# Parallel causal attention and gated feed-forward block with a shared layer norm

A Trainium2 kernel in raw Bass, and a series of changes to it. Each change is traced through the code, then its result is given.

The first phase walks eight chunks of 512 tokens: it normalises `x`, transposes it, runs the gate, up and down products and the Q projection, and stores normalised input, Q and the feed-forward base to DRAM. The second phase walks 64 batch-heads of eight query tiles, forming K and V pieces, causal scores, softmax, weights times V and the output projection added into `y`. Matrix products use a high and a low part of each operand with three terms. TensorE fills PSUM, ScalarE and VectorE evacuate the high and low parts, Pool (GpSimd) splits operands, and SP issues the DMAs. The second phase's SBUF tensors reuse the bytes of the closed stack `a`, so only semaphores and each engine's program order keep new writes behind old reads.

## The inputs

The reference program's inputs, by name, type and shape:

~~~text
L0_attn_x: float32 [4, 1024, 256]
L0_attn_Wq: float32 [256, 2048]
L0_attn_bq: float32 [2048]
L0_attn_Wk: float32 [256, 2048]
L0_attn_bk: float32 [2048]
L0_attn_Wv: float32 [256, 2048]
L0_attn_bv: float32 [2048]
L0_attn_Wo: float32 [2048, 256]
L0_attn_bo: float32 [256]
L0_ffn_w_gate: float32 [1024, 256]
L0_ffn_w_up: float32 [1024, 256]
L0_ffn_w_down: float32 [256, 1024]
~~~

## The kernel

This version passes the check below. Parts that the changes do not touch are left out, as marked.

~~~python
from contextlib import ExitStack
import numpy as np
import concourse.bass as bass
from concourse import mybir
F32 = mybir.dt.float32
F32R = mybir.dt.float32r
ALU = mybir.AluOpType
ACT = mybir.ActivationFunctionType
AX_X = mybir.AxisListType.X
P = 128
B, T, D = 4, 1024, 256
NH, DH = 16, 128
HD = NH * DH
HID = 1024
KT = D // P
BANK = 512
EPS = 1e-5
SCALE = float(np.float32(1.0) / np.sqrt(np.float32(DH)))
MASKED = -1e30
CH = 512
NC = B * T // CH
CT = CH // P
NT = B * T // P
HT = HID // P
NHD = B * NH
NI = T // P
NG = NHD * NI
VT = BANK // P
NV = NI // VT
NY = NI // 2
QTOK = T // NH
RQ = T // QTOK
QH = CH // QTOK
QB = NC * RQ
T_LAG = 2
PV_AT = {7: (0, 0, 1), 8: (0, 1, 4), 11: (1, 0, 2), 12: (1, 2, 4), 13: (1, 4, 8)}
LAST = NG + NI - 1
HILO = ((0, 0), (0, 1), (1, 0))
T_BANKS = [sum((j + 4) // 4 for j in range(i + 1)) for i in range(NI)]
def t_banks_through(g):
    return T_BANKS[-1] * (g // NI) + T_BANKS[g % NI] if g >= 0 else 0
def pv_parts(g):
    n, i = divmod(g, NI)
    return [(n - back, *PV_AT[i + back * NI]) for back in (1, 0) if i + back * NI in PV_AT and 0 <= n - back < NHD]
def pv_count(n, step):
    return n * len(PV_AT) + sum(at <= step for at in PV_AT)
def pv_chunk(n, kc):
    return pv_count(n, max(at for at, part in PV_AT.items() if part[0] == kc))
def pv_key_tile(n, kt):
    return pv_count(n, max(at for at, (_, k0, k1) in PV_AT.items() if k0 <= kt < k1))
def chunks_done(g):
    return [(n, kc) for n, kc, _, k1 in pv_parts(g) if k1 == VT * (kc + 1)]
def weight_slots(i, bank):
    tiles = list(range(VT * bank, min(VT * (bank + 1), i + 1)))
    return tiles[::-1] if bank else tiles
def score_cols(i):
    L = (i + 1) * P
    c0 = 0 if L <= BANK else BANK - L // 2
    return c0, c0 + L
E, L = 0, 1
K_AT = [((0, E), (1, E)), ((1, E), (2, E))]
V_AT = ((3, E), (4, L), (6, E), (7, E))
Y_AT = ((2, L), (3, L), (7, E), (8, E))
Y_LAST = (7, L)
# ... lines 65 to 68 left out
    def put(what, j, start, places):
        for m, (i, where) in enumerate(places):
            (early, late)[where][start + i].append((what, j, m))
# ... lines 72 to 101 left out
def attention_ffn_block(nc, x, Wq, bq, Wk, bk, Wv, bv, Wo, bo, w_gate, w_up, w_down, out):
# ... lines 103 to 114 left out
    xnT_dram = nc.dram_tensor("xnT_dram", [B, 2, P, KT, T], F32, kind="Internal").ap()
    q_dram = nc.dram_tensor("q_dram", [NHD, P, RQ, QTOK], F32, kind="Internal").ap()
    base_dram = nc.dram_tensor("base_dram", [B * T, D], F32, kind="Internal").ap()
# ... lines 118 to 125 left out
    with ctx:
        def sb(name, shape, dt, where=ctx):
            return where.enter_context(nc.sbuf_tensor(name, shape, dt))
        def sb2(name, shape, where=ctx):
            return [sb(f"{name}_{part}", shape, F32R, where) for part in ("hi", "lo")]
        def sem(name):
            return ctx.enter_context(nc.semaphore(name))
        ident = sb("ident", [P, P], F32)
        mask = sb("mask", [P, P], F32)
        bias_rows = sb("bias_rows", [3 * NH, P], F32)
        bias = sb("bias", [P, 3 * NH], F32)
        bqs_sb = sb("bqs_sb", [P, RQ], F32)
        bq_sb, bk_sb, bv_sb = (bias[:, j * NH:(j + 1) * NH] for j in range(3))
        a = ExitStack()
        raw_w = sb("raw_w", [P, 3 * KT * HID], F32, a)
        sil = sb("sil", [P, 2, CH], F32, a)
        y_stage = sb("y_stage", [P, 2, 2, D], F32, a)
        wgT = sb2("wgT", [P, KT, HID], a)
        wuT = sb2("wuT", [P, KT, HID], a)
        xnT_a = sb2("xnT_a", [P, 2, KT, CH], a)
        wdT = sb2("wdT", [P, HT, D], a)
        x_sb = sb("x_sb", [P, NT, D], F32, a)
        hid = sb2("hid", [P, HT, CH], a)
        wq = sb2("wq", [P, KT, HD], a)
        xn_sb = sb("xn_sb", [P, CT, D], F32, a)
        bo_sb = sb("bo_sb", [P, D], F32, a)
        stats = sb("stats", [P, CT, 6], F32, a)
        mean_var = sb("mean_var", [P, NT, 2], F32, a)
        var_eps = sb("var_eps", [P, NT], F32, a)
        std = sb("std", [P, NT], F32, a)
        rstd = sb("rstd", [P, NT], F32, a)
        newton = sb("newton", [P, NT], F32, a)
        a.close()
        wg_raw = raw_w[:, 0:KT * HID].rearrange("p (n d) -> p n d", d=D)
        wu_raw = raw_w[:, KT * HID:2 * KT * HID].rearrange("p (n d) -> p n d", d=D)
        wd_raw = raw_w[:, 2 * KT * HID:3 * KT * HID].rearrange("p (n h) -> p n h", h=HID)
        wq_raw = raw_w[:, 0:KT * HD].rearrange("p (k n) -> p k n", k=KT)
        q_stage = raw_w[:, 0:2 * 2 * CH].rearrange("p (b h c r) -> p b h c r", b=2, h=QH, c=2)
        v = sb2("v", [P, 2, NI, 2 * DH])
        xnT = sb2("xnT", [P, KT, T])
        wk_raw = sb("wk_raw", [P, 2, KT, DH], F32)
        wk = sb2("wk", [P, 2, KT, DH])
        wv_raw = sb("wv_raw", [P, KT, 2 * DH], F32)
        wv = sb2("wv", [P, KT, 2 * DH])
        q_raw = sb("q_raw", [P, 2, RQ, QTOK], F32)
        q = sb2("q", [P, 2, BANK])
        wo_raw = sb("wo_raw", [P, 2, D], F32)
        wo = sb2("wo", [P, 2, D])
        k = sb2("k", [P, 2, T])
        prob = sb("prob", [P, 3, T], F32)
        pT_full = sb2("pT_full", [P, VT, BANK])
        pT_diag = sb2("pT_diag", [P, VT * (VT + 1), P])
        oT_even = sb2("oT_even", [P, T])
        oT_odd = sb2("oT_odd", [P, BANK])
        y = sb("y", [P, NI, D], F32)
        neg_max = sb("neg_max", [P, 4], F32)
        row_sum = sb("row_sum", [P, 4], F32)
        inv_sum = sb("inv_sum", [P, 4], F32)
        def pb(name, cols):
            return ctx.enter_context(nc.psum_tensor(name, [P, cols], F32))
        s_ps = [pb("s_ps0", 2 * BANK), pb("s_ps1", 2 * BANK)]
        t_ps = [pb("t_ps0", BANK), pb("t_ps1", BANK)]
        o_ps = pb("o_ps", BANK)
        m_ps = pb("m_ps", BANK)
        s_x = [sem(f"s_x{n}") for n in range(NC)]
        s_wg, s_wu = ([sem(f"s_{w}{half}") for half in range(2)] for w in ("wg", "wu"))
        s_wd, s_wqraw = sem("s_wd"), sem("s_wqraw")
        s_bias, s_bo = sem("s_bias"), sem("s_bo")
        s_xst = [sem("s_xst0"), sem("s_xst1")]
        s_yst = [sem("s_yst0"), sem("s_yst1")]
        s_qst = [sem("s_qst0"), sem("s_qst1")]
        s_qload = [sem("s_qload0"), sem("s_qload1")]
        s_xload = [sem("s_xload_hi"), sem("s_xload_lo")]
        s_wkraw = [sem("s_wkraw0"), sem("s_wkraw1")]
        s_wvraw, s_woraw = sem("s_wvraw"), sem("s_woraw")
        s_base = [sem(f"s_base{j}") for j in range(NY)]
        s_out = [sem(f"s_out{j}") for j in range(NY)]
        s_const, s_biasT, s_bcol, s_bqs = sem("s_const"), sem("s_biasT"), sem("s_bcol"), sem("s_bqs")
        s_stat = sem("s_stat")
        s_veps = sem("s_veps")
        s_std = sem("s_std")
        s_xn = sem("s_xn")
        s_ta = sem("s_ta")
        s_tahi = sem("s_tahi")
        s_talo = sem("s_talo")
        s_gate, s_up = sem("s_gate"), sem("s_up")
        s_silu, s_h = sem("s_silu"), sem("s_h")
        s_hidhi, s_hid = sem("s_hidhi"), sem("s_hid")
        s_xbo = sem("s_xbo")
        s_down = sem("s_down")
        s_ffn = sem("s_ffn")
        s_wqhi, s_wq = sem("s_wqhi"), sem("s_wq")
        s_qk = sem("s_qk")
# ... lines 219 to 233 left out
        def piece_ps(piece):
            where = bank_of[piece]
            return m_ps[:, :] if where == "m" else s_ps[where][:, BANK:2 * BANK]
        a_first = [("wg", 0, 0), ("wg", 1, 0), ("x", 0, 0), ("x", 0, 1), ("wu", 0, 0), ("wu", 1, 0)]
        a_after = {(0, 0): [("wg", 0, 1), ("wg", 1, 1)], (0, 1): [("wu", 0, 1), ("wu", 1, 1)],
                   (0, 2): [("wd", 0), ("wd", 1)], (0, 4): [("wd", 2), ("wd", 3)]}
        for c in range(NC - 1):
            a_after[c, 3] = [("x", c + 1, kt) for kt in range(KT)]
        a_banks = a_first + [b for key in sorted(a_after) for b in a_after[key]]
        a_bank_no = {b: j for j, b in enumerate(a_banks)}
        A_WIDE = 8
        BIAS_AT, WQ_AT = 5, 6
        def q_ps(cb):
            return t_ps[cb % 2][:, :]
        def a_ps(j):
            return (t_ps[0], t_ps[1], o_ps, m_ps)[j % 4] if j < A_WIDE else t_ps[j % 2]
        def a_copied_before(j):
            return j - 3 if j < A_WIDE else j - 1
        def a_dst(b, part):
            if b[0] == "x":
                return xnT_a[part][:, b[1] % 2, b[2], :]
            if b[0] == "wd":
                return wdT[part][:, 2 * b[1]:2 * b[1] + 2, :].rearrange("p n d -> p (n d)")
            _, kt, half = b
            return (wgT if b[0] == "wg" else wuT)[part][:, kt, half * BANK:(half + 1) * BANK]
        def pT_written(t, i, bank):
            if bank:
                i -= VT
                return t["diag"][:, (VT - 1) * (VT + 1) - VT * i - i:(VT - 1) * (VT + 1) + i + 1:VT + 2, :]
            if i >= VT:
                return t["full"][:, :, (i - VT) * P:(i - VT + 1) * P]
            return t["diag"][:, 1 + i:1 + i + VT * i + i + 1:VT + 1, :]
        def pT_read(t, kc, kt):
            if kt < VT * kc:
                return t["full"][:, kt, :]
            k = kt - VT * kc
            first = (VT - 1 - k) * (VT + 1) if kc else k * (VT + 1) + 1 + k
            return t["diag"][:, first:first + VT - k, :].rearrange("p n t -> p (n t)")
        def t_ps_used(tb, i, bank):
            cols = len(weight_slots(i, bank)) * P
            return t_ps[tb % 2][:, 0:cols].rearrange("p (n t) -> p n t", t=P)
        pT = [{"full": pT_full[part], "diag": pT_diag[part]} for part in range(2)]
        def o_slot(n, kc):
            pair = n // 2
            if n % 2 == 0:
                freed_by = ("y", pair - 1, 2 * kc + 1)
                dst = [t[:, kc * BANK:(kc + 1) * BANK] for t in oT_even]
            else:
                freed_by = ("y", pair, 1) if kc else ("y", pair - 1, 3)
                dst = [t[:, :] for t in oT_odd]
            return dst, (freed_by if freed_by[1] >= 0 else None)
        std_groups = [(0, 1), (1, 2), (2, NC)]
        block = ctx.enter_context(nc.Block())
        @block.sync
        def _(eng):
            def load_x(c):
                eng.dma_start(x_sb[:, c * CT:(c + 1) * CT, :], x_rows[:, c * CT:(c + 1) * CT, :]).then_inc(s_x[c], 16)
            def load_half(raw, w, half, done):
                n = slice(half * HT // 2, (half + 1) * HT // 2)
                eng.dma_start(raw[:, n, :], w.rearrange("(n p) d -> p n d", p=P)[:, n, :]).then_inc(done[half], 16)
# ... lines 294 to 301 left out
            eng.dma_start(bo_sb[:, :], bo.partition_broadcast(P)).then_inc(s_bo, 16)
            for c in range(2, NC):
                load_x(c)
            def store_xnT(c):
                eng.wait_ge(s_talo, a_bank_no[("x", c, KT - 1)] + 1)
                b, half = divmod(c, T // CH)
                for part in range(2):
                    eng.dma_start(xnT_dram[b, part][:, :, half * CH:(half + 1) * CH],
                                  xnT_a[part][:, c % 2, :, :].bitcast(F32)).then_inc(s_xst[c % 2], 16)
            def store_base(c):
                for d in range(2):
                    eng.wait_ge(s_ffn, 2 * c + d + 1)
                    t0 = c * CT + 2 * d
                    eng.dma_start(base_rows[:, t0:t0 + 2, :], y_stage[:, d, :, :]).then_inc(s_yst[d], 16)
            def store_q(c):
                for c2 in range(RQ // 2):
                    u = c * RQ // 2 + c2
                    eng.wait_ge(s_qout, 2 * u + 2)
                    dst = q_dram[QH * c:QH * (c + 1), :, 2 * c2:2 * c2 + 2, :]
                    eng.dma_start(dst.rearrange("h p c r -> p h c r"), q_stage[:, u % 2]).then_inc(s_qst[u % 2], 16)
            store_xnT(0)
            eng.wait_ge(s_ta, a_bank_no[("wu", KT - 1, 1)] + 1)
            eng.dma_start(wq_raw, Wq_rows).then_inc(s_wqraw, 16)
            for c in range(NC):
                if c + 1 < NC:
                    store_xnT(c + 1)
                if c == NC - 1:
                    break
                store_q(c)
                store_base(c)
            def load_xnT(b):
                for part in range(2):
                    eng.dma_start(xnT[part][:, :, :].bitcast(F32), xnT_dram[b, part]).then_inc(s_xload[part], 16)
            def load_wk(n):
                h = n % NH
                if n >= 2:
                    eng.wait_ge(s_split, split_no[("Wk", n - 2)] + 1)
                eng.dma_start(wk_raw[:, n % 2, :, :], Wk_rows[:, :, h * DH:(h + 1) * DH]).then_inc(s_wkraw[n % 2], 16)
            def load_wv(pair):
                h = 2 * pair % NH
                if pair >= 1:
                    eng.wait_ge(s_split, split_no[("Wv", pair - 1)] + 1)
                eng.dma_start(wv_raw[:, :, :], Wv_rows[:, :, h * DH:(h + 2) * DH]).then_inc(s_wvraw, 16)
            def load_wo(pair):
                h = 2 * pair % NH
                if pair >= 1:
                    eng.wait_ge(s_split, split_no[("Wo", pair - 1)] + 1)
                eng.dma_start(wo_raw[:, :, :], Wo_rows[:, h:h + 2, :]).then_inc(s_woraw, 16)
            def load_base(b, j):
                if b >= 1:
                    eng.wait_ge(s_out[j], 16 * b)
                t0 = b * NI + 2 * j
                eng.dma_start(y[:, 2 * j:2 * j + 2, :], base_rows[:, t0:t0 + 2, :]).then_inc(s_base[j], 16)
            def store_out(b, j):
                eng.wait_ge(s_pout, out_count[("y", (b + 1) * NH // 2 - 1, j)])
                t0 = b * NI + 2 * j
                eng.dma_start(out_rows[:, t0:t0 + 2, :], y[:, 2 * j:2 * j + 2, :]).then_inc(s_out[j], 16)
            def load_q(n):
                if n >= 2:
                    eng.wait_ge(s_q, 2 * (n - 1))
                eng.dma_start(q_raw[:, n % 2], q_dram[n]).then_inc(s_qload[n % 2], 16)
            eng.wait_ge(s_up, NC * HT)
            for slot in range(2):
                eng.wait_ge(s_xst[slot], 32 * (NC // 2))
            load_xnT(0)
            load_wk(0)
            load_wv(0)
            store_q(NC - 1)
            eng.wait_ge(s_qout, QB)
            for slot in range(2):
                eng.wait_ge(s_qst[slot], 4 * QB)
            load_q(0)
            load_q(1)
            load_wk(1)
            store_base(NC - 1)
            load_wo(0)
            for slot in range(2):
                eng.wait_ge(s_yst[slot], 16 * NC)
            for j in range(NY):
                load_base(0, j)
            for n in range(NHD):
                b = n // NH
                if n + 2 < NHD:
                    load_wk(n + 2)
                if n % 2 == 0 and n // 2 + 1 < NHD // 2:
                    load_wv(n // 2 + 1)
                if n % 2 == 0 and n:
                    load_wo(n // 2)
                if n % NH == 0 and n:
                    for j in range(NY):
                        store_out(b - 1, j)
                        load_base(b, j)
                if n % NH == NH - 2 and b + 1 < B:
                    eng.wait_ge(s_fill, piece_no[("K", n + 1, 1)] + 1)
                    load_xnT(b + 1)
                if n + 2 < NHD:
                    load_q(n + 2)
            for j in range(NY):
                store_out(B - 1, j)
            for j in range(NY):
                eng.wait_ge(s_out[j], 16 * B)
        @block.gpsimd
        def _(eng):
            eng.memset(ident[:, :], 0.0).then_inc(s_const, 1)
            eng.memset(mask[:, :], 0.0).then_inc(s_const, 1)
            eng.wait_ge(s_const, 2)
            eng.affine_select(out=ident[:, :], in_=ident[:, :], compare_op=ALU.not_equal, fill=1.0,
                              base=0, pattern=[[-1, P]], channel_multiplier=1).then_inc(s_const, 1)
            eng.affine_select(out=mask[:, :], in_=mask[:, :], compare_op=ALU.is_ge, fill=MASKED,
                              base=0, pattern=[[-1, P]], channel_multiplier=1).then_inc(s_const, 1)
            count = {}
            def split(dst, src, sem_hi, sem_lo, index):
                count[id(sem_hi)] = count.get(id(sem_hi), 0) + 1
                eng.tensor_scalar(index(dst[0]), src, 1.0, 1.0, ALU.mult, ALU.mult).then_inc(sem_hi, 1)
                eng.wait_ge(sem_hi, count[id(sem_hi)])
                eng.tensor_tensor(index(dst[1]), src, index(dst[0]), ALU.subtract).then_inc(sem_lo, 1)
            for c in range(NC):
                for ht in range(HT):
                    u = c * HT + ht
# ... lines 421 to 429 left out
                    split(hid, sil[:, u % 2, :], s_hidhi, s_hid, lambda t: t[:, ht, :])
            eng.wait_ge(s_up, NC * HT)
            def split_weight(which):
                what, j = which
# ... lines 434 to 443 left out
                else:
                    eng.wait_ge(s_woraw, 16 * (j + 1))
                    if j:
                        eng.wait_ge(s_fill, piece_no[("y", j - 1, NY - 1)] + 1)
                    split(wo, wo_raw[:, :, :], s_splithi, s_split, lambda t: t[:, :, :])
            def split_q(n, half):
                if half == 0:
                    eng.wait_ge(s_qload[n % 2], 16 * (n // 2 + 1))
                if n:
                    eng.wait_ge(s_qk, NI * (n - 1) + 4 * (half + 1))
                rows = slice(half * QTOK // 2, (half + 1) * QTOK // 2)
                split(q, q_raw[:, n % 2, :, rows].rearrange("p c r -> p r c"), s_qhi, s_q,
                      lambda t: t[:, half, :].rearrange("p (r c) -> p r c", c=RQ))
# ... lines 457 to 475 left out
        def _(eng):
            def roots(j):
                t0, t1 = std_groups[j][0] * CT, std_groups[j][1] * CT
                eng.wait_ge(s_veps, j + 1)
                eng.activation(std[:, t0:t1], var_eps[:, t0:t1], ACT.Sqrt).then_inc(s_std, 1)
            def part_hi(b):
                j = a_bank_no[b]
                eng.wait_ge(s_ta, j + 1)
                if b[0] == "x" and b[1] >= 2:
                    eng.wait_ge(s_up, (b[1] - 1) * HT)
                    eng.wait_ge(s_xst[b[1] % 2], 32 * (b[1] // 2))
                eng.activation(a_dst(b, 0), a_ps(j)[:, :], ACT.Copy).then_inc(s_tahi, 1)
            def bias_columns():
                eng.wait_ge(s_biasT, 1)
                eng.activation(bias[:, :], o_ps[:, 0:3 * NH], ACT.Copy).then_inc(s_bcol, 1)
                eng.wait_ge(s_bcol, 1)
                eng.activation(bqs_sb[:, :], bq_sb, ACT.Copy, scale=SCALE).then_inc(s_bqs, 1)
            def wq_hi():
                eng.wait_ge(s_wqraw, 16)
                for kt in range(KT):
                    eng.activation(wq[0][:, kt, :], wq_raw[:, kt, :], ACT.Copy, scale=SCALE).then_inc(s_wqhi, 1)
            def q_hi(c):
                if c == 0:
                    eng.wait_ge(s_bqs, 1)
                for cb in range(RQ):
                    j = c * RQ + cb
                    u = j // 2
                    eng.wait_ge(s_qfill, j + 1)
                    if u >= 2 and cb % 2 == 0:
                        eng.wait_ge(s_qst[u % 2], 16 * (u // 2))
                    eng.activation(q_stage[:, u % 2, :, cb % 2, :], q_ps(cb).rearrange("p (h r) -> p h r", h=QH),
                                   ACT.Identity, bias=bqs_sb[:, cb:cb + 1]).then_inc(s_qout, 1)
            roots(0)
            for b in a_first:
                part_hi(b)
            for c in range(NC):
                for ht in range(HT):
                    u = c * HT + ht
                    eng.wait_ge(s_gate, u + 1)
                    if u >= 2:
                        eng.wait_ge(s_hid, u - 1)
                    eng.activation(sil[:, u % 2, :], s_ps[u % 2][:, 0:CH], ACT.Silu).then_inc(s_silu, 1)
                    if ht == 1 and c + 1 < len(std_groups):
                        roots(c + 1)
                    for b in a_after.get((c, ht), []):
                        part_hi(b)
                    if c == 0 and ht == BIAS_AT:
                        bias_columns()
                    if c == 0 and ht == WQ_AT:
                        wq_hi()
                q_hi(c)
            eng.wait_ge(s_hid, NC * HT)
            def piece_out(piece):
                what, j, m = piece
                ps = piece_ps(piece)
                if what == "y":
                    return
                eng.wait_ge(s_fill, piece_no[piece] + 1)
                if what == "K":
                    if j >= 2 and m == 0:
                        eng.wait_ge(s_qk, NI * (j - 1))
                    h = j % NH
                    eng.activation(k[0][:, j % 2, m * BANK:(m + 1) * BANK], ps, ACT.Identity,
                                   bias=bk_sb[:, h:h + 1]).then_inc(s_fillhi, 1)
                elif what == "V":
                    if j == 0 and m == 0:
                        for slot in range(2):
                            eng.wait_ge(s_yst[slot], 16 * NC)
                    if j >= 2:
                        eng.wait_ge(s_pv, pv_key_tile(2 * j - 3, 2 * m + 1))
                    eng.activation(v[0][:, j % 2, 2 * m:2 * m + 2, :].rearrange("p n d -> p (n d)"), ps,
                                   ACT.Copy).then_inc(s_fillhi, 1)
            for piece in before:
                piece_out(piece)
            for g in range(LAST + 1):
                j = g - 1
                if 0 <= j < NG:
                    L = (j % NI + 1) * P
                    eng.wait_ge(s_max, j + 1)
                    if j >= 3:
                        eng.wait_ge(s_t, t_banks_through(j - 3))
                    c0, c1 = score_cols(j % NI)
                    eng.activation(prob[:, j % 3, 0:L], s_ps[j % 2][:, c0:c1], ACT.Exp,
                                   bias=neg_max[:, j % 4:j % 4 + 1],
                                   accum_out=row_sum[:, j % 4:j % 4 + 1]).then_inc(s_exp, 1)
                for piece in early[g]:
                    piece_out(piece)
                for n, kc in chunks_done(g):
                    eng.wait_ge(s_pv, pv_chunk(n, kc))
                    dst, freed_by = o_slot(n, kc)
                    if freed_by:
                        eng.wait_ge(s_fill, piece_no[freed_by] + 1)
                    h = n % NH
                    eng.activation(dst[0], o_ps[:, :], ACT.Identity, bias=bv_sb[:, h:h + 1]).then_inc(s_ohi, 1)
                for piece in late[g]:
                    piece_out(piece)
                j = g - T_LAG
                if 0 <= j < NG:
                    n, i = divmod(j, NI)
                    if n and i % VT == 0:
                        eng.wait_ge(s_pv, pv_chunk(n - 1, i // VT))
                    for bank in range(i // VT + 1):
                        tb = t_banks_through(j - 1) + bank
                        eng.wait_ge(s_t, tb + 1)
                        eng.activation(pT_written(pT[0], i, bank), t_ps_used(tb, i, bank), ACT.Copy)\
                           .then_inc(s_thi, 1)
        @block.vector
        def _(eng):
            chain = [0]
            def link(ins):
                chain[0] += 1
                ins.then_inc(s_stat, 1)
                eng.wait_ge(s_stat, chain[0])
            def statistics(c):
                eng.wait_ge(s_x[c], 16)
                for t in range(CT):
                    ins = eng.bn_stats(stats[:, t, :], x_sb[:, c * CT + t, :])
                link(ins)
                for t in range(CT):
                    ins = eng.bn_aggr(mean_var[:, c * CT + t, :], stats[:, t, :])
                link(ins)
            def plus_eps(j):
                t0, t1 = std_groups[j][0] * CT, std_groups[j][1] * CT
                eng.tensor_scalar(var_eps[:, t0:t1], mean_var[:, t0:t1, 1], EPS, None, ALU.add).then_inc(s_veps, 1)
            def inverse_std(j):
                t0, t1 = std_groups[j][0] * CT, std_groups[j][1] * CT
                r, w, s = rstd[:, t0:t1], newton[:, t0:t1], var_eps[:, t0:t1]
                eng.wait_ge(s_veps, j + 1)
                eng.wait_ge(s_std, j + 1)
                link(eng.reciprocal(r, std[:, t0:t1]))
                link(eng.tensor_tensor(w, r, r, ALU.mult))
                link(eng.tensor_tensor(w, w, s, ALU.mult))
                link(eng.tensor_scalar(w, w, -0.5, 1.5, ALU.mult, ALU.add))
                link(eng.tensor_tensor(r, r, w, ALU.mult))
            def normed(c):
                if c:
                    eng.wait_ge(s_ta, a_bank_no[("x", c - 1, KT - 1)] + 1)
                for j in range(CT):
                    t = c * CT + j
                    ins = eng.tensor_scalar(xn_sb[:, j, :], x_sb[:, t, :], mean_var[:, t, 0:1], rstd[:, t:t + 1],
                                            ALU.subtract, ALU.mult)
                ins.then_inc(s_xn, 1)
            def part_lo(b):
                j = a_bank_no[b]
                eng.wait_ge(s_tahi, j + 1)
                eng.tensor_tensor(a_dst(b, 1), a_ps(j)[:, :], a_dst(b, 0), ALU.subtract).then_inc(s_talo, 1)
            def base_out(c):
                eng.wait_ge(s_xbo, c + 1)
                for d in range(2):
                    eng.wait_ge(s_down, 2 * c + d + 1)
                    if c:
                        eng.wait_ge(s_yst[d], 16 * c)
                    t0 = c * CT + 2 * d
                    eng.tensor_tensor(y_stage[:, d, :, :].rearrange("p n d -> p (n d)"), (o_ps, m_ps)[d][:, :],
                                      x_sb[:, t0:t0 + 2, :].rearrange("p n d -> p (n d)"), ALU.add).then_inc(s_ffn, 1)
            def wq_lo():
                for kt in range(KT):
                    eng.wait_ge(s_wqhi, kt + 1)
                    eng.scalar_tensor_tensor(out=wq[1][:, kt, :], in0=wq_raw[:, kt, :], scalar=SCALE,
                                             in1=wq[0][:, kt, :], op0=ALU.mult, op1=ALU.subtract).then_inc(s_wq, 1)
            statistics(0)
            plus_eps(0)
            inverse_std(0)
            normed(0)
            for b in a_first:
                part_lo(b)
            for c in range(NC):
                for ht in range(HT):
                    u = c * HT + ht
                    if c == 0 and ht == 1:
                        statistics(1)
                        plus_eps(1)
                    if c == 0 and ht >= 3:
                        statistics(ht - 1)
                    if c == 1 and ht == 0:
                        statistics(NC - 1)
                        plus_eps(2)
                    eng.wait_ge(s_up, u + 1)
                    eng.wait_ge(s_silu, u + 1)
                    eng.tensor_tensor(sil[:, u % 2, :], sil[:, u % 2, :], s_ps[u % 2][:, CH:2 * CH], ALU.mult)\
                       .then_inc(s_h, 1)
                    if ht == 1 and c + 1 < len(std_groups):
                        inverse_std(c + 1)
                    if ht == 2 and c + 1 < NC:
                        normed(c + 1)
                    for b in a_after.get((c, ht), []):
                        part_lo(b)
                    if c == 0 and ht == WQ_AT:
                        wq_lo()
                base_out(c)
            eng.wait_ge(s_bcol, 1)
            eng.wait_ge(s_const, 4)
            eng.wait_ge(s_hid, NC * HT)
            def piece_out(piece):
                what, j, m = piece
                ps = piece_ps(piece)
                if what == "y":
                    b, pair = divmod(j, NH // 2)
                    eng.wait_ge(s_fill, piece_no[piece] + 1)
                    if pair == 0:
                        eng.wait_ge(s_base[m], 16 * (b + 1))
                    if pair:
                        eng.wait_ge(s_pout, out_count[("y", j - 1, m)])
                    rows = y[:, 2 * m:2 * m + 2, :].rearrange("p n d -> p (n d)")
                    eng.tensor_tensor(rows, ps, rows, ALU.add).then_inc(s_pout, 1)
                    return
                eng.wait_ge(s_fillhi, hi_count[piece])
                if what == "K":
                    h, cols = j % NH, slice(m * BANK, (m + 1) * BANK)
                    eng.scalar_tensor_tensor(out=k[1][:, j % 2, cols], in0=ps, scalar=bk_sb[:, h:h + 1],
                                             in1=k[0][:, j % 2, cols], op0=ALU.add, op1=ALU.subtract)\
                       .then_inc(s_pout, 1)
                else:
                    hi, lo = (t[:, j % 2, 2 * m:2 * m + 2, :].rearrange("p n d -> p (n d)") for t in v)
                    eng.tensor_tensor(lo, ps, hi, ALU.subtract).then_inc(s_pout, 1)
            for piece in before:
                piece_out(piece)
            for g in range(LAST + 1):
                if g < NG:
                    eng.wait_ge(s_qk, g + 1)
                    c0, c1 = score_cols(g % NI)
                    diagonal = s_ps[g % 2][:, c1 - P:c1]
                    eng.tensor_tensor(diagonal, diagonal, mask[:, :], ALU.add).then_inc(s_masked, 1)
                    eng.wait_ge(s_masked, g + 1)
                    eng.tensor_reduce(neg_max[:, g % 4:g % 4 + 1], s_ps[g % 2][:, c0:c1], AX_X, ALU.max,
                                      negate=True).then_inc(s_max, 1)
                for piece in early[g]:
                    piece_out(piece)
                if 1 <= g <= NG:
                    j = g - 1
                    eng.wait_ge(s_exp, j + 1)
                    if j >= 4:
                        eng.wait_ge(s_norm, j - 3)
# ... lines 709 to 718 left out
                if 0 <= j < NG:
                    n, i = divmod(j, NI)
                    for bank in range(i // VT + 1):
                        tb = t_banks_through(j - 1) + bank
                        eng.wait_ge(s_thi, tb + 1)
                        hi, lo = (pT_written(t, i, bank) for t in pT)
                        eng.tensor_tensor(lo, t_ps_used(tb, i, bank), hi, ALU.subtract).then_inc(s_tlo, 1)
        @block.tensor
        def _(eng):
            def product(dst, terms):
                for j, (sta, mov) in enumerate(terms):
                    for s, m in HILO:
                        ins = eng.matmul(dst, sta[s], mov[m], start=(j == 0 and (s, m) == HILO[0]),
                                         stop=(j == len(terms) - 1 and (s, m) == HILO[-1]))
                return ins
            def parts(t, index):
                return [index(t[0]), index(t[1])]
# ... lines 736 to 770 left out
            def down(c):
# ... lines 772 to 774 left out
                for d in range(2):
                    if c:
                        eng.wait_ge(s_ffn, 2 * (c - 1) + d + 1)
                    for t2 in range(2):
                        t = 2 * d + t2
# ... lines 780 to 783 left out
            def transpose_bias():
                eng.wait_ge(s_bias, 48)
                eng.wait_ge(s_talo, A_WIDE)
                eng.transpose(o_ps[:, 0:3 * NH], bias_rows[:, :], ident[0:3 * NH, 0:3 * NH]).then_inc(s_biasT, 1)
            def project_q(c):
                if c == 0:
                    eng.wait_ge(s_wq, KT)
                if c + 1 < NC:
                    eng.wait_ge(s_talo, a_bank_no[("x", c + 1, KT - 1)] + 1)
                for cb in range(RQ):
                    j = c * RQ + cb
                    if j >= 2:
                        eng.wait_ge(s_qout, j - 1)
                    terms = [(parts(wq, lambda t: t[:, kt, cb * P:(cb + 1) * P]),
                              parts(xnT_a, lambda t: t[:, c % 2, kt, :])) for kt in range(KT)]
                    product(q_ps(cb), terms).then_inc(s_qfill, 1)
            for b in a_first:
                transposes(b)
            for c in range(NC):
                for ht in range(HT):
                    gate_up(c, ht)
# ... lines 805 to 809 left out
                if c == 0:
                    eng.wait_ge(s_bcol, 1)
                down(c)
            eng.wait_ge(s_h, NC * HT)
            def issue_piece(piece):
                what, j, m = piece
# ... lines 816 to 818 left out
                elif bank_of[piece] == "m":
                    eng.wait_ge(s_ffn, 2 * NC)
                if what == "y":
                    if m == 0:
# ... lines 823 to 825 left out
                    for t2 in range(2):
                        even = parts(oT_even, lambda t: t[:, (2 * m + t2) * P:(2 * m + t2 + 1) * P])
                        odd = parts(oT_odd, lambda t: t[:, (m % 2 * 2 + t2) * P:(m % 2 * 2 + t2 + 1) * P])
                        terms = [(o, parts(wo, lambda t: t[:, hh, :])) for hh, o in enumerate((even, odd))]
                        ins = product(ps[:, t2 * D:(t2 + 1) * D], terms)
                    ins.then_inc(s_fill, 1)
# ... lines 832 to 835 left out
                        eng.wait_ge(s_xload[part], 16 * (j * heads_per // NH + 1))
                if what == "K":
                    if m == 0:
                        eng.wait_ge(s_split, split_no[("Wk", j)] + 1)
                    terms = [(parts(wk, lambda t: t[:, j % 2, kt, :]),
                              parts(xnT, lambda t: t[:, kt, m * BANK:(m + 1) * BANK])) for kt in range(KT)]
                    ins = product(ps, terms)
                else:
                    if m == 0:
                        eng.wait_ge(s_split, split_no[("Wv", j)] + 1)
                    for t2 in range(2):
                        st = 2 * m + t2
                        terms = [(parts(xnT, lambda t: t[:, kt, st * P:(st + 1) * P]),
                                  parts(wv, lambda t: t[:, kt, :])) for kt in range(KT)]
                        ins = product(ps[:, t2 * 2 * DH:(t2 + 1) * 2 * DH], terms)
                ins.then_inc(s_fill, 1)
            def scores(g):
                n, i = divmod(g, NI)
                if i == 0:
                    eng.wait_ge(s_pout, out_count[("K", n, 1)])
                if i % 4 == 0:
                    eng.wait_ge(s_q, 2 * n + i // 4 + 1)
                if g >= 2:
                    eng.wait_ge(s_exp, g - 1)
                if i in (4, 5):
                    for piece in [p for s in range(i - 4, 4, 2) for p in early[n * NI + s]]:
                        eng.wait_ge(s_pout, out_count[piece])
                c0, c1 = score_cols(i)
                qi = parts(q, lambda t: t[:, i // 4, (i % 4) * P:(i % 4 + 1) * P])
                for p0, p1 in ((c0, min(c1, BANK)), (BANK, c1)):
                    if p0 < p1:
                        ki = parts(k, lambda t: t[:, n % 2, p0 - c0:p1 - c0])
                        ins = product(s_ps[g % 2][:, p0:p1], [(qi, ki)])
                ins.then_inc(s_qk, 1)
            def transpose_weights(g):
                i = g % NI
                eng.wait_ge(s_norm, g + 1)
                for bank in range(i // VT + 1):
                    tb = t_banks_through(g - 1) + bank
                    if tb >= 2:
                        eng.wait_ge(s_tlo, tb - 1)
                    for slot, kt in enumerate(weight_slots(i, bank)):
                        ins = eng.transpose(t_ps[tb % 2][:, slot * P:(slot + 1) * P],
                                            prob[:, g % 3, kt * P:(kt + 1) * P], ident[:, :])
                    ins.then_inc(s_t, 1)
            def weights_times_v(n, kc, k0, k1):
                last = VT * (kc + 1) - 1
                if k0 == 0:
                    eng.wait_ge(s_tlo, t_banks_through(n * NI + last))
                    if n % 2 == 0 and kc == 0:
                        eng.wait_ge(s_pout, out_count[("V", n // 2, 3)])
                    if n or kc:
                        eng.wait_ge(s_olo, n * NV + kc)
                for kt in range(k0, k1):
                    c0 = max(0, kt - VT * kc) * P
                    vi = parts(v, lambda t: t[:, n // 2 % 2, kt, (n % 2) * DH:(n % 2 + 1) * DH])
                    pi = [pT_read(t, kc, kt) for t in pT]
                    for s, m in HILO:
                        ins = eng.matmul(o_ps[:, c0:BANK], vi[s], pi[m], start=(kt == 0 and (s, m) == HILO[0]),
                                         stop=(kt == last and (s, m) == HILO[-1]))
                ins.then_inc(s_pv, 1)
            for piece in before:
                issue_piece(piece)
            for g in range(LAST + 1):
                if g < NG:
                    scores(g)
                for piece in early[g]:
                    issue_piece(piece)
                for part in pv_parts(g):
                    weights_times_v(*part)
                for piece in late[g]:
                    issue_piece(piece)
                if 0 <= g - T_LAG < NG:
                    transpose_weights(g - T_LAG)
_INS = ["L0_attn_x", "L0_attn_Wq", "L0_attn_bq", "L0_attn_Wk", "L0_attn_bk", "L0_attn_Wv", "L0_attn_bv",
        "L0_attn_Wo", "L0_attn_bo", "L0_ffn_w_gate", "L0_ffn_w_up", "L0_ffn_w_down"]
def kernel(**inputs):
    import concourse.bacc as bacc
    from concourse.bass_utils import run_bass_kernel_spmd
    nc = bacc.Bacc("TRN2", target_bir_lowering=False, num_devices=1)
    arrays, args = {}, []
    for name in _INS:
        arr = np.ascontiguousarray(inputs[name])
        arrays[f"in_{name}"] = arr
        args.append(nc.dram_tensor(f"in_{name}", arr.shape, mybir.dt.from_np(arr.dtype), kind="ExternalInput").ap())
    out = nc.dram_tensor("out_0", (B, T, D), F32, kind="ExternalOutput").ap()
# ... lines 922 to 925 left out
~~~

## The check

Each version is built for the chip and then run in the instruction-level simulator with its race detector on. The run must end, and the outputs must be finite and agree with the reference within bounds. A version can fail by a data race (a PSUM bank conflict among them), a semaphore race, a deadlock, NaN or inf, wrong values, a read of memory that it has not written, or a refusal by the build. The simulator fills memory that was never written with NaN and refuses most reads of bytes that still belong to an earlier tile.

## Change 1, to the kernel above

~~~diff
--- before.py
+++ after.py
@@ -524,7 +524,10 @@
                     if c == 0 and ht == WQ_AT:
                         wq_hi()
                 q_hi(c)
+            eng.wait_ge(s_ffn, 2 * NC)
             eng.wait_ge(s_hid, NC * HT)
+            for slot in range(2):
+                eng.wait_ge(s_yst[slot], 16 * NC)
             def piece_out(piece):
                 what, j, m = piece
                 ps = piece_ps(piece)
@@ -538,9 +541,6 @@
                     eng.activation(k[0][:, j % 2, m * BANK:(m + 1) * BANK], ps, ACT.Identity,
                                    bias=bk_sb[:, h:h + 1]).then_inc(s_fillhi, 1)
                 elif what == "V":
-                    if j == 0 and m == 0:
-                        for slot in range(2):
-                            eng.wait_ge(s_yst[slot], 16 * NC)
                     if j >= 2:
                         eng.wait_ge(s_pv, pv_key_tile(2 * j - 3, 2 * m + 1))
                     eng.activation(v[0][:, j % 2, 2 * m:2 * m + 2, :].rearrange("p n d -> p (n d)"), ps,
@@ -666,6 +666,8 @@
             eng.wait_ge(s_bcol, 1)
             eng.wait_ge(s_const, 4)
             eng.wait_ge(s_hid, NC * HT)
+            for slot in range(2):
+                eng.wait_ge(s_yst[slot], 16 * NC)
             def piece_out(piece):
                 what, j, m = piece
                 ps = piece_ps(piece)
~~~

The change moves the ScalarE wait on `s_yst` from the first V piece to the point before all pieces, adds a ScalarE wait on `s_ffn` there, and adds the `s_yst` wait on VectorE. Two things are to be checked: whether `store_base(NC - 1)` can complete without any piece that these engines have yet to run, and whether every write to `v` follows the last read of `y_stage`.

`store_base` runs for c = 0 to 6 in SP's chunk loop and for c = 7 later, one DMA per slot, so each `s_yst[slot]` ends at 8 × 16 = 128, which is `16 * NC`. From `eng.wait_ge(s_up, NC * HT)` to that last call SP waits on `s_up`, `s_xst`, `s_qout`, `s_qst` and `s_ffn`. `base_out(7)`, which raises `s_ffn` to 16, waits on `s_xbo`, `s_down` and `s_yst[d]` at 112. ScalarE's pieces increment only `s_fillhi` and VectorE's only `s_pout`, and no wait listed here names either. `q_hi(7)`, `base_out(7)` and `down(7)` precede the pieces on their own engines, so the new waits end.

Per partition, counted from the start of `raw_w`, `v_hi` takes bytes 0 to 16383 and `v_lo` 16384 to 32767; `y_stage` lies at 28672 to 32767. ScalarE writes `v[0]` and VectorE writes the low part of `v` only inside `piece_out`, after each has seen 128 in both slots. By the Trainium skill's DMA page the full increment means a transfer has landed, so all reads of `y_stage` are over before any write to `v`.

Verdict: it passes the check.

Result: the version passed the check.

## Change 2, on top of change 1

~~~diff
--- before.py
+++ after.py
@@ -167,10 +167,10 @@
         wk = sb2("wk", [P, 2, KT, DH])
         wv_raw = sb("wv_raw", [P, KT, 2 * DH], F32)
         wv = sb2("wv", [P, KT, 2 * DH])
+        wo_raw = sb("wo_raw", [P, 2, D], F32)
+        wo = sb2("wo", [P, 2, D])
         q_raw = sb("q_raw", [P, 2, RQ, QTOK], F32)
         q = sb2("q", [P, 2, BANK])
-        wo_raw = sb("wo_raw", [P, 2, D], F32)
-        wo = sb2("wo", [P, 2, D])
         k = sb2("k", [P, 2, T])
         prob = sb("prob", [P, 3, T], F32)
         pT_full = sb2("pT_full", [P, VT, BANK])
@@ -373,8 +373,8 @@
             load_q(0)
             load_q(1)
             load_wk(1)
+            load_wo(0)
             store_base(NC - 1)
-            load_wo(0)
             for slot in range(2):
                 eng.wait_ge(s_yst[slot], 16 * NC)
             for j in range(NY):
@@ -666,8 +666,6 @@
             eng.wait_ge(s_bcol, 1)
             eng.wait_ge(s_const, 4)
             eng.wait_ge(s_hid, NC * HT)
-            for slot in range(2):
-                eng.wait_ge(s_yst[slot], 16 * NC)
             def piece_out(piece):
                 what, j, m = piece
                 ps = piece_ps(piece)
@@ -874,6 +872,8 @@
                 eng.wait_ge(s_norm, g + 1)
                 for bank in range(i // VT + 1):
                     tb = t_banks_through(g - 1) + bank
+                    if tb == 0:
+                        eng.wait_ge(s_bcol, 1)
                     if tb >= 2:
                         eng.wait_ge(s_tlo, tb - 1)
                     for slot, kt in enumerate(weight_slots(i, bank)):
~~~

The change allocates `wo_raw` and `wo` ahead of `q_raw` and `q`, issues `load_wo(0)` before `store_base(NC - 1)`, drops VectorE's `s_yst` wait and adds an `s_bcol` wait in `transpose_weights`. Two things are to be checked: whether VectorE's first write to `v_lo` follows the stores from `y_stage`, and whether `split_q` writes `q_lo` only after `down(NC - 1)` has finished reading `wdT_hi`.

VectorE's K and V pieces begin with `eng.wait_ge(s_fillhi, hi_count[piece])`. ScalarE's `piece_out` increments `s_fillhi`, and ScalarE still waits for `s_yst[slot]` at 128 before its first piece. The first `lo` write into `v` therefore follows all eight stores of each `y_stage` slot, and this place holds.

Per partition from the start of `raw_w`, `wdT_hi` begins at byte 81920. With `wo_raw` and `wo` at 61440 to 67583, `q_raw` runs to 75775, `q_hi` to 79871 and `q_lo` from 79872 to 83967. The second half of `q_lo` is 2048 bytes on rows 0 and 1 of `wdT_hi`.

For n = 0 `split_q` skips its `if n:` wait and rests on `s_qload[0]` at 16. SP issues `load_q(0)` after `s_qout` reaches `QB` = 128, ahead of `store_base(NC - 1)` and its `s_ffn` waits. `s_qout` follows `s_qfill`, which `project_q` increments, while `down(c)` closes each chunk on TensorE. That chain stops short of `down(7)`: its last products into `m_ps` still read `wdT_hi` while Pool's subtract is free to write `q_lo`.

Verdict: it fails with a data race.

Result: the version failed with a data race.

~~~text
RaceCondition: Single-core race (core 0)
WRITE(q_lo) without proper synchronization with prior op READ(wdT_hi) which is PE instruction #2396, but this WRITE is only synchronized with PE instructions through #2321.
Prior Instruction I-17586 :  PE Matmult out=[dt.float32@m_ps_set+256:[[512, 128], [1, 256]]] in=[dt.float32r@wdT_hi_set:[[2048, 128], [1, 256]], dt.float32r@hid_lo_set+384:[[4096, 128], [1, 128]]] start_tensor_calc=False stop_tensor_calc=False tile_size=(128, 128) tile_position=(0, 0) 
Current Instruction I-1057 :  PL TensorTensor wait:S[s_qhi]>=2 out=[dt.float32r@q_lo_set+512:[[1024, 128], [1, 512]]] in=[dt.float32@q_raw_set+32:[[2048, 128], [1, 32], [64, 16]], dt.float32r@q_hi_set+512:[[1024, 128], [1, 512]]] op=AluOpType.subtract  update:S[s_q]++1
~~~

## Change 3, on top of change 1

~~~diff
--- before.py
+++ after.py
@@ -167,10 +167,10 @@
         wk = sb2("wk", [P, 2, KT, DH])
         wv_raw = sb("wv_raw", [P, KT, 2 * DH], F32)
         wv = sb2("wv", [P, KT, 2 * DH])
+        wo_raw = sb("wo_raw", [P, 2, D], F32)
+        wo = sb2("wo", [P, 2, D])
         q_raw = sb("q_raw", [P, 2, RQ, QTOK], F32)
         q = sb2("q", [P, 2, BANK])
-        wo_raw = sb("wo_raw", [P, 2, D], F32)
-        wo = sb2("wo", [P, 2, D])
         k = sb2("k", [P, 2, T])
         prob = sb("prob", [P, 3, T], F32)
         pT_full = sb2("pT_full", [P, VT, BANK])
@@ -373,8 +373,8 @@
             load_q(0)
             load_q(1)
             load_wk(1)
+            load_wo(0)
             store_base(NC - 1)
-            load_wo(0)
             for slot in range(2):
                 eng.wait_ge(s_yst[slot], 16 * NC)
             for j in range(NY):
@@ -874,6 +874,8 @@
                 eng.wait_ge(s_norm, g + 1)
                 for bank in range(i // VT + 1):
                     tb = t_banks_through(g - 1) + bank
+                    if tb == 0:
+                        eng.wait_ge(s_bcol, 1)
                     if tb >= 2:
                         eng.wait_ge(s_tlo, tb - 1)
                     for slot, kt in enumerate(weight_slots(i, bank)):
~~~

The change allocates `wo_raw` and `wo` ahead of `q_raw` and `q`, issues `load_wo(0)` before `store_base(NC - 1)`, and adds an `s_bcol` wait in `transpose_weights`. Two things are to be checked: whether `split_q` writes `q_lo` only after `down(NC - 1)` has finished reading `wdT_hi`, and whether `wo_raw` and `wo` are written only after the last reads of `wuT_lo` and `xnT_a_hi`.

`split(q, ...)` with half = 1 writes the upper 2048 bytes of `q_lo`. Per partition from the start of `raw_w`, the new order puts `q_raw` at 67584, `q_hi` at 75776 and `q_lo` at 79872 to 83967, so that half covers 81920 to 83967, the first two rows of `wdT_hi`. In `split_q` head 0 has no `s_qk` wait; it rests on `s_qload[0]` at 16. `load_q(0)` leaves SP after `s_qout` is 128 and each `s_qst` is 512, which count evacuated and stored `project_q` products. `down(7)`, the last call of TensorE's chunk loop, reports through `s_down` to VectorE's `base_out` and then `s_ffn`, which SP first awaits at 15 and 16 in `store_base(NC - 1)`, after issuing `load_q(0)`. The write to `q_lo` is unordered against `down(7)` reading `wdT_hi`.

`wo_raw` and `wo_hi` fill 61440 to 65535, over `wuT_lo`, and `wo_lo` fills 65536 to 67583, over slot 0 of `xnT_a_hi`. SP issues `load_wo(0)` after `s_up` at 64, `s_xst` at 128 and `s_qout` at 128, which close those reads. Pool writes `wo` after `s_woraw`, so this place holds, and the race on `q_lo` remains.

Verdict: it fails with a data race.

Result: the version failed with a data race.

~~~text
RaceCondition: Single-core race (core 0)
WRITE(q_lo) without proper synchronization with prior op READ(wdT_hi) which is PE instruction #2396, but this WRITE is only synchronized with PE instructions through #2321.
Prior Instruction I-17588 :  PE Matmult out=[dt.float32@m_ps_set+256:[[512, 128], [1, 256]]] in=[dt.float32r@wdT_hi_set:[[2048, 128], [1, 256]], dt.float32r@hid_lo_set+384:[[4096, 128], [1, 128]]] start_tensor_calc=False stop_tensor_calc=False tile_size=(128, 128) tile_position=(0, 0) 
Current Instruction I-1057 :  PL TensorTensor wait:S[s_qhi]>=2 out=[dt.float32r@q_lo_set+512:[[1024, 128], [1, 512]]] in=[dt.float32@q_raw_set+32:[[2048, 128], [1, 32], [64, 16]], dt.float32r@q_hi_set+512:[[1024, 128], [1, 512]]] op=AluOpType.subtract  update:S[s_q]++1
~~~

## Change 4, on top of change 1

This one passes the check and is taken as given; later changes start from it.

~~~diff
--- before.py
+++ after.py
@@ -541,6 +541,9 @@
                     eng.activation(k[0][:, j % 2, m * BANK:(m + 1) * BANK], ps, ACT.Identity,
                                    bias=bk_sb[:, h:h + 1]).then_inc(s_fillhi, 1)
                 elif what == "V":
+                    if j == 0 and m == 0:
+                        for slot in range(2):
+                            eng.wait_ge(s_yst[slot], 16 * NC)
                     if j >= 2:
                         eng.wait_ge(s_pv, pv_key_tile(2 * j - 3, 2 * m + 1))
                     eng.activation(v[0][:, j % 2, 2 * m:2 * m + 2, :].rearrange("p n d -> p (n d)"), ps,
@@ -874,6 +877,8 @@
                 eng.wait_ge(s_norm, g + 1)
                 for bank in range(i // VT + 1):
                     tb = t_banks_through(g - 1) + bank
+                    if tb == 0:
+                        eng.wait_ge(s_bcol, 1)
                     if tb >= 2:
                         eng.wait_ge(s_tlo, tb - 1)
                     for slot, kt in enumerate(weight_slots(i, bank)):
~~~

## Change 5, on top of change 4

~~~diff
--- before.py
+++ after.py
@@ -524,10 +524,7 @@
                     if c == 0 and ht == WQ_AT:
                         wq_hi()
                 q_hi(c)
-            eng.wait_ge(s_ffn, 2 * NC)
             eng.wait_ge(s_hid, NC * HT)
-            for slot in range(2):
-                eng.wait_ge(s_yst[slot], 16 * NC)
             def piece_out(piece):
                 what, j, m = piece
                 ps = piece_ps(piece)
~~~

The change removes ScalarE's waits on `s_ffn` and `s_yst` ahead of its pieces, leaving the `s_yst` wait at the first V piece. Two things are to be checked: whether the K pieces write `k_hi` only after `down(NC - 1)` has finished reading `wdT`, and whether the writes to `v_hi` and `v_lo` on both engines follow the last store from `y_stage`.

`k_hi` takes bytes 83968 to 92159 per partition from the start of `raw_w`, over `wdT_hi` from its byte 2048 and the first 2048 bytes of `wdT_lo`. ScalarE writes it after `eng.wait_ge(s_fill, piece_no[piece] + 1)`, and a K piece's last matmul carries that increment. TensorE issues pieces after the chunk loop, which ends with `down(7)`. The Trainium skill's TensorE page says matmuls complete in program order, so the first `s_fill` comes after all reads of `wdT`.

`y_stage` lies at 28672 to 32767, inside `v_lo` (16384 to 32767). VectorE, the writer of `v_lo`, keeps its wait for `s_yst[slot]` at 128 ahead of all pieces. ScalarE writes `v_hi`, bytes 0 to 16383; its K pieces touch no `v`, and (V, 0, 0) waits for 128 too. Under `v_hi` lies `q_stage`, bytes 0 to 8191. The last `s_yst` increments come from `store_base(NC - 1)`, issued after SP saw each `s_qst` at `4 * QB` = 512, so the stores from `q_stage` are also over before `v_hi` is written.

Verdict: it passes the check.

Result: the version passed the check.
